# A change to a kernel

A Trainium2 kernel in raw Bass. Each change is traced through the code before it is run; then its result is given, and at the end why.

## The inputs

From the reference program:

~~~python
kernel_name = 'mk_decoder_postln_d2_seqx_r4_30f02d'
~~~

The reference program's inputs, by name, type and shape:

~~~text
x: float32 [8, 256, 512]
ctx_2048: float32 [8, 256, 512]
L0_attn_Wq: float32 [512, 512]
L0_attn_bq: float32 [512]
L0_attn_Wk: float32 [512, 512]
L0_attn_bk: float32 [512]
L0_attn_Wv: float32 [512, 512]
L0_attn_bv: float32 [512]
L0_attn_Wo: float32 [512, 512]
L0_attn_bo: float32 [512]
L0_attn_Wi: float32 [512, 1]
L0_attn_bi: float32 [1]
L0_xattn_time_decay: float32 [512]
L0_xattn_time_first: float32 [512]
L0_ffn_gate_w: float32 [16, 512]
L0_ffn_gate_up_packed: int32 [16, 64, 768]
L0_ffn_gate_up_scales: float32 [16, 4, 768]
L0_ffn_down_packed: int32 [16, 48, 512]
L0_ffn_down_scales: float32 [16, 3, 512]
L0_ffn_shared_gate_up_packed: int32 [64, 768]
L0_ffn_shared_gate_up_scales: float32 [4, 768]
L0_ffn_shared_down_packed: int32 [48, 512]
L0_ffn_shared_down_scales: float32 [3, 512]
L1_attn_Wqkv: float32 [1536, 512]
L1_attn_bqkv: float32 [1536]
L1_attn_Wout: float32 [512, 512]
L1_attn_bout: float32 [512]
L1_xattn_Wq: float32 [512, 512]
L1_xattn_Wk: float32 [512, 512]
L1_xattn_Wv: float32 [512, 512]
L1_ffn_gate_up_packed: int32 [2816, 64]
L1_ffn_gate_up_scales: float16 [4, 2816]
L1_ffn_down_packed: int32 [512, 176]
L1_ffn_down_scales: float16 [11, 512]
~~~

## The kernel

This version passes the check below. Parts that the changes do not touch are left out, as marked.

~~~python
from contextlib import ExitStack
import numpy as np
import concourse.bass as bass
from concourse import mybir
F32 = mybir.dt.float32
F32R = mybir.dt.float32r
F16 = mybir.dt.float16
BF16 = mybir.dt.bfloat16
F8 = mybir.dt.float8e4
I32 = mybir.dt.int32
ALU = mybir.AluOpType
ACT = mybir.ActivationFunctionType
AX = mybir.AxisListType
P = 128
B, S, D = 8, 256, 512
T = B * S
C = D // P
# ... lines 18 to 20 left out
H0, HD0 = 16, 32
KEEP = min(max(1, int(S * 0.2)), S - 1)
MIN_TOKENS = 32
SLOTS = 64
# ... lines 25 to 72 left out
class Chain:
    def __init__(self, eng, sem, base=0):
        self.eng, self.sem, self.base, self.n = eng, sem, base, 0
    def __call__(self, ins):
        self.n += 1
        ins.then_inc(self.sem, 1)
        self.eng.wait_ge(self.sem, self.base + self.n)
# ... lines 80 to 83 left out
def layer_norm(nc, g, src, dst, layer, out_dram=None):
    with ExitStack() as ctx:
        def sb(name, shape, dt=F32):
            return ctx.enter_context(nc.sbuf_tensor(f"{name}_n{layer}", shape, dt))
# ... lines 88 to 99 left out
        def _(pe):
            def mean(t):
                if t >= 2:
                    pe.wait_ge(centred_ready, base + t - 1)
                for c in range(C):
                    mm = pe.matmul(mean_ps[t % 2][:, :], g.const("mean"), tile(src, t)[:, c, :],
# ... lines 106 to 121 left out
        def _(dve):
            def centre(t):
# ... lines 124 to 126 left out
                dve.tensor_tensor(centred[t % 2][:, :, :], tile(src, t), bc(mean_ps[t % 2][:, :], 1, [P, C, TT]),
                                  ALU.subtract).then_inc(centred_ready, 1)
            centre(0)
            for t in range(NT):
# ... lines 131 to 133 left out
                dve.tensor_tensor(tile(dst, t), centred[t % 2][:, :, :], bc(rs[t % 2][:, :], 1, [P, C, TT]),
# ... lines 135 to 153 left out
        def _(sp):
            sp.wait_ge(normed, base + NT)
            if out_dram is not None:
                sp.dma_start(out_dram, dst[:, :, :]).then_inc(g.stored, 16)
                sp.wait_ge(g.stored, g.stored_base + 16)
def sparse_select(nc, g, a):
    with ExitStack() as ctx:
        def sb(name, shape, dt=F32):
            return ctx.enter_context(nc.sbuf_tensor("s_" + name, shape, dt))
        def sem(name):
            return ctx.enter_context(nc.semaphore("s_" + name))
# ... lines 165 to 181 left out
        row_ps = [ctx.enter_context(nc.psum_tensor(f"s_row{i}", [P, 512], F32)) for i in range(2)]
        xsel_ps = [ctx.enter_context(nc.psum_tensor(f"s_xs{i}", [P, 512], F32)) for i in range(2)]
        loaded, weights, wib_ready = sem("loaded"), sem("weights"), sem("wib_ready")
# ... lines 185 to 191 left out
        def _(sp):
# ... lines 193 to 196 left out
            for t in range(NT):
                sp.dma_start(g.xt[:, :, t * TT:(t + 1) * TT], a["xt"][:, :, t * TT:(t + 1) * TT]).then_inc(loaded, 16)
            for dst, src in ((wk[:, :, :], a["wk0"]), (wv[:, :, :], a["wv0"]), (bk[:, :], a["bk0"]), (bv[:, :], a["bv0"])):
                sp.dma_start(dst, src).then_inc(weights, 16)
            with sp.Fori(0, B // 2) as i:
                for u in range(2):
                    sp.wait_ge(gathered, 2 * i + u + 1)
                    sp.dma_start(xtok[u][:, :, :], a["xtok"][:, bass.ds(4 * i + 2 * u, 2), :]).then_inc(tok_loaded[u], 16)
# ... lines 205 to 209 left out
        def _(act):
# ... lines 211 to 214 left out
            with act.Fori(0, B // 2) as i:
                for u in range(2):
                    act.wait_ge(gathered, 2 * i + u + 3)
                    act.activation(xsel[:, :, bass.ds(2 * i + u, 1), :],
                                   xsel_ps[u][:, :].rearrange("p (c o s) -> p c o s", c=C, o=1),
                                   ACT.Copy).then_inc(xsel_copied, 1)
        @block.vector
        def _(dve):
# ... lines 223 to 228 left out
            step(dve.tensor_reduce(own[:, :], sel[:, :, :], AX.X, ALU.add))
# ... lines 230 to 236 left out
            dve.tensor_reduce(n_ge, ge[:, :, :, :].rearrange("p b q j -> p (b q) j"), AX.X, ALU.add)
            step(dve.tensor_reduce(n_gt, gt[:, :, :, :].rearrange("p b q j -> p (b q) j"), AX.X, ALU.add))
# ... lines 239 to 242 left out
            step(dve.tensor_reduce(ties, ge[:, :, :, :].rearrange("p b q j -> p (b q) j"), AX.X, ALU.add))
            step(dve.tensor_tensor(ties, ties, n_gt, ALU.add))
# ... lines 245 to 255 left out
            dve.wait_ge(weights, 64)
            dve.wait_ge(zeroed, 2)
            for m in range(C):
                dve.wait_ge(row_done, 3 + m)
                ps = row_ps[m % 2][:, :].rearrange("p (b s) -> p b s", b=B)
                for j in range(4):
                    r = slice(32 * j, 32 * j + 32)
                    last = dve.scalar_tensor_tensor(g.keys[r, m, :, j * SLOTS:(j + 1) * SLOTS], valid[r, :, 0:SLOTS],
                                                    bk[r, m:m + 1], ps[r, :, :], ALU.mult, ALU.add)
                last.then_inc(row_used, 1)
            for b in range(B):
                dve.wait_ge(row_done, 3 + C + b)
                ps = row_ps[b % 2][:, :].rearrange("p (n two d) -> p n two d", two=2, d=HD0)
                for u in range(2):
                    r = slice(64 * u, 64 * u + 64)
                    last = dve.tensor_copy(g.values[r, b, :, 32 * u:32 * u + 32], ps[r, :, u, :])
                last.then_inc(row_used, 1)
        @block.tensor
        def _(pe):
            pe.wait_ge(wib_ready, 1)
            for t in range(NT):
                for c in range(C):
                    mm = pe.matmul(imp_ps[:, t * TT:(t + 1) * TT], wib[:, c, :], g.xt[:, c, t * TT:(t + 1) * TT],
                                   start=c == 0, stop=c == C - 1)
                mm.then_inc(imp_done, 1)
            pe.wait_ge(sel_ready, 1)
            sel_v = sel[:, :, :].rearrange("p (b q) s -> p b q s", q=2)
            for n in range(2):
                for q in range(2):
                    mm = pe.matmul(row_ps[n][:, :], g.const("ones"), sel_v[:, 4 * n:4 * n + 4, q, :],
                                   start=q == 0, stop=q == 1)
                mm.then_inc(row_done, 1)
            pe.sem_inc(gathered, 2)
            pe.sem_inc(xsel_copied, 2)
            with pe.Fori(0, B // 2) as i:
                for u in range(2):
                    pe.wait_ge(tok_loaded[u], 16 * i + 16)
                    pe.wait_ge(xsel_copied, 2 * i + u + 1)
                    for c in range(C):
                        for q in range(2):
                            mm = pe.matmul(xsel_ps[u][:, c * P:(c + 1) * P], xtok[u][:, q, c * P:(c + 1) * P],
                                           sel[:, bass.ds(4 * i + 2 * u + q, 1), :], start=q == 0, stop=q == 1)
                    mm.then_inc(gathered, 1)
            pe.wait_ge(xsel_copied, B + 2)
            pe.wait_ge(weights, 64)
            for m in range(C):
                pe.wait_ge(row_used, m + 1)
                for c in range(C):
                    mm = pe.matmul(row_ps[m % 2][:, :], wk[:, c, m * P:(m + 1) * P], xsel[:, c, :, 0:SLOTS],
                                   start=c == 0, stop=c == C - 1)
                mm.then_inc(row_done, 1)
            for b in range(B):
                pe.wait_ge(row_used, C + b + 1)
                for c in range(C):
                    pe.matmul(row_ps[b % 2][:, :], xsel[:, c, b, :], wv[:, c, :], start=c == 0, stop=False)
                pe.matmul(row_ps[b % 2][:, :], valid[0:1, b, :], bv[:, :], start=False, stop=True).then_inc(row_done, 1)
def sparse_attention(nc, g, a):
    scale = HD0 ** -0.5
    with ExitStack() as ctx:
        def sb(name, shape, dt=F32):
            return ctx.enter_context(nc.sbuf_tensor("a0_" + name, shape, dt))
        def sem(name):
            return ctx.enter_context(nc.semaphore("a0_" + name))
        def ps(name, shape):
            return ctx.enter_context(nc.psum_tensor("a0_" + name, shape, F32))
        wq = sb("wq", [P, C, D])
        wo = sb("wo", [P, C, D])
        bq = sb("bq", [P, C])
        bo = sb("bo", [P, C])
        q_sb = sb("q", [P, C, S])
        v_sb = sb("v", [P, H0 // 2, 64])
        e_sb = [sb(f"e{i}", [P, H0, SLOTS]) for i in range(2)]
        mx = [sb(f"mx{i}", [P, H0]) for i in range(2)]
        e0 = [sb(f"e0{i}", [P, H0]) for i in range(2)]
        den = [sb(f"den{i}", [P, H0]) for i in range(2)]
        pt = sb("pt", [P, H0 // 2, S])
# ... lines 332 to 422 stand in the diff
                    dve.wait_ge(exped, 2 * b + q + 1)
                    step(dve.tensor_reduce(den[q][:, :], e_sb[q][:, :, :], AX.X, ALU.add))
                    step(dve.scalar_tensor_tensor(den[q][:, :], e0[q][:, :], float(S - SLOTS), den[q][:, :],
                                                  ALU.mult, ALU.add))
# ... lines 427 to 438 stand in the diff
    PIECES = C * (B // BP)
    with ExitStack() as ctx:
        def sb(name, shape, dt=F32):
            return ctx.enter_context(nc.sbuf_tensor("w_" + name, shape, dt))
        def sem(name):
            return ctx.enter_context(nc.semaphore("w_" + name))
        decay = sb("decay", [P, C])
        first = sb("first", [P, C])
        w_dec = sb("w_dec", [P, C])
        w_row = sb("w_row", [P, C, BP, S])
        names = ("pp", "prev", "eb", "kb", "kv", "aa", "bb", "e1", "e2", "num")
        buf = {n: [sb(f"{n}{i}", [P, BP, S]) for i in range(2)] for n in names}
        loaded, w_ready, row_ready = sem("loaded"), sem("w_ready"), sem("row_ready")
        den_ready, logged, inverted = sem("den_ready"), sem("logged"), sem("inverted")
        pp_done, prev_ready, diffs, exps_a, kv_ready, scanned, yexp, done, step_sem, kb_sub, e2v = (
            sem(n) for n in ("pp_done", "prev_ready", "diffs", "exps_a", "kv_ready", "scanned", "yexp", "done", "step",
                             "kb_sub", "e2v"))
        def piece(n):
            c, h = n // (B // BP), n % (B // BP)
            sl = slice(h * BP * S, (h + 1) * BP * S)
            k = g.xt[:, c, sl].rearrange("p (b s) -> p b s", b=BP)
            v = g.aux[:, c, sl].rearrange("p (b s) -> p b s", b=BP)
            return c, k, v
        def flat(x):
            return x[:, :, :].rearrange("p b s -> p (b s)")
        block = ctx.enter_context(nc.Block())
        @block.sync
        def _(sp):
            sp.dma_start(decay[:, :], a["decay"]).then_inc(loaded, 16)
            sp.dma_start(first[:, :], a["first"]).then_inc(loaded, 16)
            sp.dma_start(g.aux[:, :, :], a["ct"]).then_inc(loaded, 16)
        @block.scalar
        def _(act):
            act.wait_ge(loaded, 48)
            act.activation(w_dec[:, :], decay[:, :], ACT.Exp).then_inc(w_ready, 1)
            def early_prev(n):
                i = n % 2
                act.wait_ge(pp_done, n + 1)
                if n >= 2:
                    act.wait_ge(diffs, n - 1)
                act.activation(buf["prev"][i][:, :, 1:S], buf["pp"][i][:, :, 0:S - 1], ACT.Copy).then_inc(prev_ready, 1)
            def early(n):
                i = n % 2
                c, k, v = piece(n)
                if n == 0:
                    early_prev(n)
                act.wait_ge(diffs, n + 1)
                act.activation(buf["eb"][i][:, :, :], buf["eb"][i][:, :, :], ACT.Exp, bias=w_dec[:, c:c + 1])
                act.wait_ge(kb_sub, n + 1)
                act.activation(buf["kb"][i][:, :, :], buf["kb"][i][:, :, :], ACT.Exp).then_inc(exps_a, 1)
                act.activation(buf["e2"][i][:, :, :], buf["e2"][i][:, :, :], ACT.Exp)
                act.activation(buf["e1"][i][:, :, :], buf["e1"][i][:, :, :], ACT.Exp, scale=-1.0).then_inc(yexp, 1)
# ... lines 491 to 520 left out
        def _(dve):
# ... lines 522 to 525 left out
            for c in range(C):
                last = dve.tensor_scalar(w_row[:, c, :, :], w_row[:, c, :, :], w_dec[:, c:c + 1], None, ALU.add)
# ... lines 528 to 530 left out
            def front(n):
# ... lines 532 to 537 left out
                dve.tensor_tensor_scan(flat(buf["pp"][i]), w_row[:, c, :, :].rearrange("p b s -> p (b s)"),
                                       k.rearrange("p b s -> p (b s)"), FAR, ALU.add, ALU.max).then_inc(pp_done, 1)
            def middle(n):
# ... lines 541 to 547 left out
                step(dve.scalar_tensor_tensor(flat(buf["e1"][i]), k.rearrange("p b s -> p (b s)"), first[:, c:c + 1],
                                              flat(buf["prev"][i]), ALU.add, ALU.subtract))
# ... lines 550 to 552 left out
            def scans(n):
                i = n % 2
                dve.wait_ge(exps_a, n + 1)
                dve.tensor_tensor_scan(flat(buf["bb"][i]), flat(buf["eb"][i]), flat(buf["kb"][i]), 0.0, ALU.mult, ALU.add)
                dve.wait_ge(kv_ready, n + 1)
                step(dve.tensor_tensor_scan(flat(buf["aa"][i]), flat(buf["eb"][i]), flat(buf["kv"][i]), 0.0,
                                            ALU.mult, ALU.add))
            def back(n):
# ... lines 561 to 570 left out
                dve.tensor_tensor(t1[:, :, :], t1[:, :, :], num[:, :, :], ALU.add)
                dve.tensor_tensor(t2[:, :, :], t2[:, :, :], e2[:, :, :], ALU.add).then_inc(den_ready, 1)
            def finish(n):
# ... lines 574 to 579 left out
                dve.tensor_tensor(k, k, t1[:, :, :], ALU.add).then_inc(done, 1)
# ... lines 581 to 592 left out
def route(nc, g, a):
    NTOK = T // P
    E = E_ROUTED
    with ExitStack() as ctx:
        def sb(name, shape, dt=F32):
            return ctx.enter_context(nc.sbuf_tensor("r_" + name, shape, dt))
        def sem(name):
            return ctx.enter_context(nc.semaphore("r_" + name))
# ... lines 601 to 621 left out
        def _(pe):
            pe.wait_ge(loaded, 16)
            for t in range(NT):
                for c in range(C):
                    mm = pe.matmul(logit_ps[:, t * TT:(t + 1) * TT], wg[:, c, :], g.xt[:, c, t * TT:(t + 1) * TT],
# ... lines 627 to 638 left out
        def _(act):
            for t in range(NT):
                act.wait_ge(logits, t + 1)
                act.activation(lt[:, t * TT:(t + 1) * TT], logit_ps[:, t * TT:(t + 1) * TT], ACT.Copy).then_inc(copied, 1)
            act.wait_ge(shifted, 1)
            act.activation(p[:, :, :], p[:, :, :], ACT.Exp).then_inc(exped, 1)
            for t in range(NT):
                act.wait_ge(back, t + 1)
                act.activation(ct[:, t * TT:(t + 1) * TT], logit_ps[:, t * TT:(t + 1) * TT], ACT.Copy).then_inc(ct_ready, 1)
        @block.vector
        def _(dve):
# ... lines 650 to 655 left out
            step(dve.tensor_reduce(m[:, :], p[:, :, :], AX.X, ALU.add))
# ... lines 657 to 664 left out
            step(dve.tensor_tensor(big[0][:, :, :, :], big[0][:, :, :, :], big[1][:, :, :, :], ALU.add))
            step(dve.tensor_reduce(rank[:, :, :], big[0][:, :, :, :], AX.X, ALU.add))
            step(dve.tensor_scalar(rank[:, :, :], rank[:, :, :], TOP_K - 0.5, None, ALU.is_lt))
            step(dve.tensor_tensor(p[:, :, :], p[:, :, :], rank[:, :, :], ALU.mult))
            step(dve.tensor_reduce(m[:, :], p[:, :, :], AX.X, ALU.add))
# ... lines 670 to 676 left out
def experts(nc, g, a):
# ... lines 678 to 683 left out
    with ExitStack() as ctx:
        def sb(name, shape, dt=F32):
            return ctx.enter_context(nc.sbuf_tensor(f"x_{name}", shape, dt))
        def sem(name):
            return ctx.enter_context(nc.semaphore("x_" + name))
# ... lines 689 to 713 left out
        def each_tile(eng, output, product, down, between, late=0):
            def tile(tau, e, u, t, first=False):
                for o in range(NO):
                    output(tau, e, u, t, o)
                    if o % 2 == late:
                        if o >= 2:
                            product(tau, t, o // 2 - 1)
                        elif not first:
                            product(tau - 1, (t - 1) % NT, G_I - 1)
                    if not first:
# ... lines 724 to 727 left out
            tile(0, 0, 0, 0, first=True)
            with eng.Fori(0, E_ROUTED // 2) as i:
# ... lines 730 to 744 left out
        def _(sp):
            def raw(e):
                for half in range(2):
                    r = slice(64 * half, 64 * half + 64)
                    sp.dma_start(raw_gu[r, :, :], a["gu"][bass.ds(e, 1)].rearrange("o r g n -> (o r) g n"))\
                      .then_inc(raw_landed, 16)
                    sp.dma_start(raw_d[r, :, :], a["d"][bass.ds(e, 1)].rearrange("o r g n -> (o r) g n"))\
                      .then_inc(raw_landed, 16)
            def scales(e):
                sp.dma_start(w_d[:, :, :].rearrange("p g n -> p (g n)"),
                             a["d_s"][bass.ds(e, 1), :].to_broadcast([P, G_I * N_D])).then_inc(sc_landed, 16)
            def weights_of(tau, t):
                sp.wait_ge(weighted, G_I * tau + G_I)
                sp.dma_start(cmb[t % 2][:, :], g.combine_dram[bass.ds(tau // NT if isinstance(tau, int) else tau_e[0], 1),
# ... lines 759 to 780 left out
            with sp.Fori(0, E_ROUTED - 1) as e:
# ... lines 782 to 785 left out
        def _(pe):
            pe.sem_inc(y_done, Y_CREDIT)
            def output(tau, e, u, t, o):
                G = NO * tau + o
                if t == 0 and o == 0:
                    pe.wait_ge(gu_ready, e + 1)
                if isinstance(e, int) and e == 0 and o == 0:
                    pe.wait_ge(x_ready, t + 1)
                elif t > 0 and o == 0:
                    pe.wait_ge(x_ready, NT)
                col = (o % 2) * I_MOE + (o // 2) * P
                for q in range(G_D):
                    pe.wait_ge(*((ev_dve, 2 * G + q + 1) if q < 2 else (ev_act, 2 * G + q - 1)))
                    out = group_ps[(o * G_D + q) % G_RING]
                    for k, x in enumerate((x_hi, x_lo)):
                        mm = pe.matmul(out[:, :], w_gu[u][:, q, col:col + P], x[:, q, t * TT:(t + 1) * TT],
                                       start=k == 0, stop=k == 1)
                    mm.then_inc(group_done, 1)
# ... lines 804 to 819 left out
            def between(e, u, at):
                if at >= 1:
                    expert_now[0] = e
            each_tile(pe, output, nothing, down, between)
        @block.scalar
        def _(act):
            for t in range(NT):
                cols = slice(t * TT, (t + 1) * TT)
                act.activation(x_hi[:, :, cols], g.xt[:, :, cols], ACT.Copy).then_inc(x_high, 1)
                if t == 0:
                    convert_first = True
            act.sem_inc(ev_act, 2)
            def convert(e, u, groups):
                act.wait_ge(decoded, e + 1)
                act.activation(mark_act[:, :], raw_gu[:, 0, 0:1].bitcast(F32), ACT.Copy)
                act.activation(w_gu[u][:, groups, :], raw_gu[:, groups, :].bitcast(F8), ACT.Copy, scale=FP8_GAIN)\
                   .then_inc(gu_groups, 1)
            def output(tau, e, u, t, o):
                G = NO * tau + o
                k = part_of(t, o)
                if t == 0 and o == 0:
                    act.wait_ge(scales_ready, e + 17)
                act.wait_ge(h_done, G_I * tau + o // 2 + 1)
                for j in range(2):
                    act.wait_ge(group_done, G_D * G + j + 1)
                    act.activation(part[k][j][:, :], group_ps[(o * G_D + j) % G_RING][:, :], ACT.Copy,
                                   scale=s_gu_now[:, u, o, j:j + 1]).then_inc(ev_act, 1)
                if o % 2:
                    act.wait_ge(summed, G)
                    x = part[part_of(t, o - 1)][0]
                    act.activation(x[:, :], x[:, :], ACT.Silu).then_inc(silu_done, 1)
            def product(tau, t, n):
# ... lines 852 to 854 left out
                act.activation(h_hi[t % 2][:, n, :], h[(t * G_I + n) % 2][:, :], ACT.Copy).then_inc(h_high, 1)
            def split_down(e):
                act.wait_ge(wd_ready, e + 1)
                act.wait_ge(y_done, NT * C * e + Y_CREDIT)
                act.activation(d_hi[:, :, :], w_d[:, :, :], ACT.Copy).then_inc(d_high, 1)
            def between(e, u, at):
                if at == 1:
                    split_down(e)
                if at > 2 and more(e):
                    q = int(2 * at) - 5
                    convert(e + 1, 1 - u, slice(q, q + 1))
                if at == NT and more(e):
                    act.wait_ge(gu_groups, G_D * (e + 2))
                    act.sem_inc(gu_ready, 1)
            convert(0, 0, slice(0, G_D))
            act.wait_ge(gu_groups, 1)
            act.sem_inc(gu_ready, 1)
            act.sem_inc(gu_groups, G_D - 1)
            each_tile(act, output, product, nothing, between, late=1)
        @block.gpsimd
        def _(pool):
            pool.sem_inc(weighted, 2 * G_I)
            pool.sem_inc(h_ready, 2)
            def output(tau, e, u, t, o):
                G = NO * tau + o
                x = part[part_of(t, o)]
                pool.wait_ge(ev_dve, 2 * G + 6)
                pool.tensor_tensor(x[0][:, :], x[0][:, :], x[1][:, :], ALU.add).then_inc(summed, 1)
                if o % 2:
                    pool.wait_ge(silu_done, G_I * tau + o // 2 + 1)
                    if o == 1:
                        pool.wait_ge(cmb_landed[t % 2], landed_of(e, t))
                    x = part[part_of(t, o - 1)][0]
                    pool.tensor_tensor(x[:, :], x[:, :], cmb[t % 2][:, :], ALU.mult).then_inc(weighted, 1)
# ... lines 889 to 894 left out
            each_tile(pool, output, product, nothing, nothing)
        @block.vector
        def _(dve):
            steps = 6
            def decode(e):
# ... lines 900 to 902 left out
                dve.sem_inc(decoded, 1)
# ... lines 904 to 912 left out
            def scales_now(e, u):
                dve.tensor_copy(s_gu_now[:, u, :, :], s_gu[:, bass.ds(e, 1), :, :].rearrange("p e o g -> p (e o) g"))\
                   .then_inc(scales_ready, 1)
            def output(tau, e, u, t, o):
                G = NO * tau + o
                k = part_of(t, o)
                if t == 0 and o == 0:
                    dve.wait_ge(scales_ready, e + 17)
                for j in range(2):
                    dve.wait_ge(group_done, G_D * G + j + 3)
                    dve.wait_ge(ev_act, 2 * G + j + 3)
                    x = part[k][j][:, :]
                    dve.scalar_tensor_tensor(x, group_ps[(o * G_D + 2 + j) % G_RING][:, :],
                                             s_gu_now[:, u, o, 2 + j:3 + j], x, ALU.mult, ALU.add).then_inc(ev_dve, 1)
# ... lines 927 to 935 left out
            def down(tau, t, c):
                dve.wait_ge(y_done, C * tau + c + 1 + Y_CREDIT)
                dve.wait_ge(y_added, C * tau + c + 1)
                x = g.xt[:, c, t * TT:(t + 1) * TT]
                dve.tensor_tensor(x, x, y_ps[c % Y_RING][:, :], ALU.add).then_inc(y_added, 1)
            def between(e, u, at):
                if at == 1:
# ... lines 943 to 945 left out
                for at_which, part_of_it in ((1.5, decode), (2, decode_down), (2.5, weigh_down)):
                    if at == at_which and more(e):
                        part_of_it(e + 1)
                if at == NT and more(e):
# ... lines 950 to 954 left out
            dve.sem_inc(ev_dve, 4)
            dve.sem_inc(h_done, 2)
            dve.sem_inc(y_added, Y_RING)
# ... lines 958 to 961 left out
            for t in range(NT):
                cols = slice(t * TT, (t + 1) * TT)
                dve.wait_ge(x_high, t + 1)
                dve.tensor_tensor(x_lo[:, :, cols], g.xt[:, :, cols], x_hi[:, :, cols].bitcast(F32), ALU.subtract)\
                   .then_inc(x_ready, 1)
            dve.wait_ge(x_ready, NT)
            each_tile(dve, output, product, down, between)
LAG = 2
RING = 8
X_RING = 16
def causal_attention(nc, g, a):
    SIDE_AT = {"queries": 0, "keys": 3, "norms": 7, "values": 9, "output": 13}
    FRONT = ("queries", "keys", "norms", "values")
    def use(b, name):
        return 5 * b + (14 if name == "output" else FRONT.index(name))
    LAST_USES = 5 * B
    with ExitStack() as ctx:
        def sb(name, shape, dt=F32):
            return ctx.enter_context(nc.sbuf_tensor("c_" + name, shape, dt))
        def sem(name):
            return ctx.enter_context(nc.semaphore("c_" + name))
        def ps(name, shape):
            return ctx.enter_context(nc.psum_tensor("c_" + name, shape, F32))
        w = {n: sb(n, [P, C, D]) for n in ("wq", "wqr", "wk", "wkr", "wv", "wo")}
        bias = {n: sb(n, [P, C]) for n in ("bq", "bqr", "bk", "bkr", "bo")}
# ... lines 987 to 996 left out
        pt = [sb(f"pt{i}", [P, 3, P]) for i in range(RING)]
        at = [sb(f"at{i}", [P, C, S]) for i in range(2)]
        out_ps, den_ps, work = ps("out_ps", [P, C, S]), ps("den_ps", [P, C, S]), ps("work", [P, C, S])
        work_v = work[:, :, :].rearrange("p (k n) s -> p k (n s)", k=2)
        s_ps = [ps(f"s{i}", [P, 3, P]) for i in range(2)]
        q_loaded, k_loaded, v_loaded, o_loaded = (sem(n + "_loaded") for n in "qkvo")
        (folded, xb_ready, work_done, work_read, normed, kp_ready, s_done, exped, masked, av_done, at_ready, step_sem) = (
            sem(n) for n in ("folded", "xb_ready", "work_done", "work_read", "normed", "kp_ready", "s_done", "exped",
                             "masked", "av_done", "at_ready", "step"))
        block = ctx.enter_context(nc.Block())
        def every_batch(eng, heads):
            heads(0, 0, False, True)
            with eng.Fori(0, B // 2 - 1) as i:
                heads(2 * i + 1, 1, True, True)
                heads(2 * i + 2, 0, True, True)
            heads(B - 1, 1, True, False)
        def sides(h, b, last, following):
            for name in SIDE_AT:
                if SIDE_AT[name] == h:
                    if name == "output":
                        yield name if last else "nothing", b - 1, use(b - 1, name) if following else LAST_USES
                    elif following:
                        yield name, b + 1, use(b + 1, name)
        @block.sync
        def _(sp):
# ... lines 1022 to 1030 left out
            sp.dma_start(w["wo"][:, :, :], a["wo1"]).then_inc(o_loaded, 16)
            sp.dma_start(bias["bo"][:, :], a["bo1"]).then_inc(o_loaded, 16)
        @block.gpsimd
        def _(pool):
            def copy(b, first=False):
                if not first:
                    pool.wait_ge(work_done, use(b - 1, "values") + 1)
                pool.tensor_copy(xb[:, :, :], g.xt[:, :, bass.ts(b, S)]).then_inc(xb_ready, 1)
            def heads(b, i, last, following):
                for h in range(H1):
                    pool.wait_ge(exped, H1 * b + h + 3)
                    diagonal = pt[h % RING][:, 0:3:2, :]
                    pool.tensor_tensor(diagonal, diagonal, bc(g.const("causal"), 1, [P, 2, P]), ALU.mult)\
                        .then_inc(masked, 1)
                    if h == 0 and following:
                        copy(b + 1)
            copy(0, True)
            every_batch(pool, heads)
        @block.tensor
        def _(pe):
# ... lines 1051 to 1055 left out
            def side(name, b, i, n, first=False):
                if not first:
                    pe.wait_ge(work_read, n)
                if name == "nothing":
                    pe.sem_inc(work_done, 1)
                    return
                if name in ("queries", "keys"):
                    mm = project(w["w" + name[0]], lambda c: g.xt[:, c, bass.ts(b, S)])
# ... lines 1064 to 1073 left out
                if name == "output":
                    pe.wait_ge(at_ready, b + 1)
                    mm = project(w["wo"], lambda c: at[i][:, c, :])
                mm.then_inc(work_done, 1)
            def score(b, i, h):
# ... lines 1079 to 1082 left out
                pe.matmul(s_ps[h % 2][:, 0:2, :], kp[c % 2][:, j, 0:P], q_sb[i][:, c, :], start=True, stop=True)
                pe.matmul(s_ps[h % 2][:, 2, :], kp[c % 2][:, j, P:S], q_sb[i][:, c, P:S], start=True, stop=True)\
                  .then_inc(s_done, 1)
            def values(b, i, c, last):
# ... lines 1087 to 1089 left out
                for y in (out_ps, den_ps):
                    for k in range(2):
                        for j in range(4):
                            h = 4 * c + j
                            r = slice(32 * j, 32 * j + 32)
                            x = pt[h % RING]
# ... lines 1096 to 1101 left out
                mm.then_inc(av_done, 4)
            def heads(b, i, last, following):
                for h in range(H1 + LAG):
                    if h < H1:
                        score(b, i, h)
                    for name, of, n in sides(h, b, last, following):
# ... lines 1108 to 1111 left out
            for name in FRONT:
# ... lines 1113 to 1116 left out
                side(name, 0, 0, use(0, name), name == "queries")
            side("nothing", -1, 0, len(FRONT))
            pe.wait_ge(o_loaded, 32)
            every_batch(pe, heads)
            side("output", B - 1, 1, LAST_USES + 1)
        @block.scalar
        def _(act):
            def side(name, b, n, first=False):
                if name in ("queries", "keys"):
                    x, x2, bias_x = (q_raw, sq, bias["bq"]) if name == "queries" else (k_raw, sk, bias["bk"])
                    act.wait_ge(work_done, n + 1)
                    if not first:
# ... lines 1129 to 1136 left out
            def heads(b, i, last, following):
                for h in range(H1):
                    act.wait_ge(s_done, H1 * b + h + 1)
                    act.wait_ge(av_done, H1 * b + h + 1)
                    act.activation(pt[h % RING][:, :, :], s_ps[h % 2][:, :, :], ACT.Exp).then_inc(exped, 1)
                    for name, of, n in sides(h, b, last, following):
                        side(name, of, n)
            act.sem_inc(exped, 2)
# ... lines 1145 to 1147 left out
            every_batch(act, heads)
        @block.vector
        def _(dve):
            def side(name, b, i, n, step, first=False):
                if name == "nothing":
                    dve.wait_ge(work_done, n + 1)
                    dve.sem_inc(work_read, 1)
                if name == "output":
                    dve.wait_ge(work_done, n + 1)
                    for m in range(C):
                        x = g.xt[:, m, bass.ts(b, S)]
                        last = dve.scalar_tensor_tensor(x, work[:, m, :], bias["bo"][:, m:m + 1], x, ALU.add, ALU.add)
                    last.then_inc(work_read, 1)
                if name == "values":
                    dve.wait_ge(work_done, n + 1)
                    dve.tensor_tensor(v_sb[i][:, :, :], work_v, bc(bv[:, :], 1, [P, 2, D]), ALU.add).then_inc(work_read, 1)
                if name == "norms":
# ... lines 1165 to 1167 left out
                    if not first:
# ... lines 1169 to 1173 left out
            def spread(b, c, first=False):
                if not first:
# ... lines 1176 to 1178 left out
            def divide(b, i, c, step):
                pair = slice(c - 1, c + 1)
                dve.wait_ge(av_done, H1 * b + 4 * c + 4 + RING)
                step(dve.reciprocal(at[i][:, pair, :], den_ps[:, pair, :]))
                last = dve.tensor_tensor(at[i][:, pair, :], out_ps[:, pair, :], at[i][:, pair, :], ALU.mult)
                if c == C - 1:
                    last.then_inc(at_ready, 1)
            def heads(b, i, last, following):
                step = Chain(dve, step_sem, base + 4 * b)
                for h in range(H1 + LAG):
# ... lines 1189 to 1192 left out
                    for name, of, n in sides(h, b, last, following):
                        side(name, of, 1 - i, n, step)
                    if h == 12 and following:
                        spread(b + 1, 0)
                    if h == H1 and following:
# ... lines 1198 to 1200 left out
            dve.sem_inc(av_done, RING)
            cos, sin = (bc(rope[:, n, :], 1, [P, C, D]) for n in range(2))
            step = Chain(dve, step_sem)
            for x, landed, count in (("q", q_loaded, 80), ("k", k_loaded, 64)):
# ... lines 1205 to 1210 left out
                dve.tensor_tensor(bx, bx, br, ALU.add)
                step(dve.tensor_tensor(wx, wx, wr, ALU.add))
                dve.sem_inc(folded, 1)
# ... lines 1214 to 1221 left out
            every_batch(dve, heads)
            side("output", B - 1, 1, LAST_USES + 1, step)
def cross_attention(nc, g, a):
    SIDE_AT = {"output": 5, "queries": 8, "keys": 12, "values": 15, "query_norm": 20, "key_norm": 25}
    FRONT = ("queries", "keys", "values", "query_norm", "key_norm")
    def use(b, name):
        return 6 * b + (11 if name == "output" else FRONT.index(name))
    LAST_USE = 6 * B
    with ExitStack() as ctx:
        def sb(name, shape, dt=F32):
            return ctx.enter_context(nc.sbuf_tensor("y_" + name, shape, dt))
        def sem(name):
            return ctx.enter_context(nc.semaphore("y_" + name))
        def ps(name, shape):
            return ctx.enter_context(nc.psum_tensor("y_" + name, shape, F32))
        wq, wk, wv = (sb(n, [P, C, D]) for n in ("wq", "wk", "wv"))
# ... lines 1238 to 1244 left out
        pt = [sb(f"pt{i}", [P, 2, S]) for i in range(X_RING)]
        at = sb("at", [P, C, S])
        out_ps, den_ps = ps("out_ps", [P, C, S]), ps("den_ps", [P, C, S])
        work = ps("work", [P, C, S])
        work_v = work[:, :, :].rearrange("p (k n) s -> p k (n s)", k=2)
        s_ps = ps("s_ps", [P, 2, 2, S])
        q_loaded, k_loaded, v_loaded, ct_loaded = (sem(n + "_loaded") for n in ("q", "k", "v", "ct"))
        (zeroed, cb_ready, work_done, work_read, root_ready, normed, kp_ready, s_done, exped, av_done,
         at_ready, step_sem) = (
            sem(n) for n in ("zeroed", "cb_ready", "work_done", "work_read", "root_ready", "normed",
                             "kp_ready", "s_done", "exped", "av_done", "at_ready", "step"))
        eps = g.const("eps")[:, 1:2]
        block = ctx.enter_context(nc.Block())
        def every_batch(eng, heads):
            heads(0, 0, False, True)
            with eng.Fori(0, B // 2 - 1) as i:
                heads(2 * i + 1, 1, True, True)
                heads(2 * i + 2, 0, True, True)
            heads(B - 1, 1, True, False)
        def sides(h, b, last, following):
            for name in SIDE_AT:
                if SIDE_AT[name] == h:
                    if name == "output" and last:
                        yield name, b - 1
                    if name != "output" and following:
                        yield name, b + 1
        @block.sync
        def _(sp):
            first, rest = slice(0, 2 * S), slice(2 * S, T)
            sp.dma_start(wq[:, :, :], a["wqx"]).then_inc(q_loaded, 16)
            sp.dma_start(g.aux[:, :, first], a["ct"][:, :, first]).then_inc(ct_loaded, 16)
# ... lines 1276 to 1280 left out
        def _(pool):
# ... lines 1282 to 1287 left out
            with pool.Fori(1, B) as b:
                pool.wait_ge(work_done, use(b - 1, "values") + 1)
                pool.tensor_copy(cb[:, :, :], g.aux[:, :, bass.ts(b, S)]).then_inc(cb_ready, 1)
        @block.tensor
        def _(pe):
# ... lines 1293 to 1297 left out
            def side(name, b, n, first=False):
                if not first:
                    pe.wait_ge(work_read, n)
                if name == "queries":
                    mm = project(wq, lambda c: g.xt[:, c, bass.ts(b, S)])
# ... lines 1303 to 1314 left out
                if name == "output":
                    pe.wait_ge(at_ready, b + 1)
                    for m in range(C):
                        mm = pe.matmul(work[:, m, :], g.const("perm"), at[:, m, :], start=True, stop=True)
                mm.then_inc(work_done, 1)
            def score(b, i, h):
# ... lines 1321 to 1324 left out
                for k in range(2):
                    mm = pe.matmul(s_ps[:, h % 2, k, :], kp[c % 2][:, j, k * P:(k + 1) * P], q_sb[i][:, c, :],
                                   start=True, stop=True)
                mm.then_inc(s_done, 1)
            def values(b, i, c, last):
# ... lines 1330 to 1332 left out
                for y in (out_ps, den_ps):
                    for e in range(2):
                        for k in range(2):
                            for j in range(4):
                                pair = 4 * c + j
                                w = vp[i][e][:, k, pair, :, :] if y is out_ps else g.const("den16")[:, 32 * e:32 * e + 32]
                                mm = pe.matmul(y[32 * j:32 * j + 32, c, :], w, pt[(2 * pair + e) % X_RING][:, k, :],
                                               start=e == 0 and k == 0, stop=e == 1 and k == 1,
                                               skip_group_check=True)
                mm.then_inc(av_done, 8)
            def heads(b, i, last, following):
                for h in range(HX + LAG):
                    if h < HX:
                        score(b, i, h)
                    for name, of in sides(h, b, last, following):
                        side(name, of, use(of, name))
                        if name == "queries" and not last:
                            pe.sem_inc(work_done, 1)
# ... lines 1351 to 1353 left out
            for name in FRONT:
                if name in ("queries", "keys", "values"):
                    pe.wait_ge({"queries": q_loaded, "keys": k_loaded, "values": v_loaded}[name], 16)
                side(name, 0, use(0, name), name == "queries")
            every_batch(pe, heads)
            side("output", B - 1, LAST_USE)
        @block.scalar
        def _(act):
            def side(name, b, n, first=False):
                if name in ("queries", "keys"):
                    x, x2, k = (q_raw, sq, 1) if name == "queries" else (k_raw, sk, 2)
                    act.wait_ge(work_done, n + 1)
                    if not first:
                        act.wait_ge(normed, 2 * b - 2 + k)
                    act.activation(x2[:, :, :], work[:, :, :], ACT.Square)
                    act.activation(x[:, :, :], work[:, :, :], ACT.Copy).then_inc(work_read, 1)
# ... lines 1370 to 1375 left out
            def heads(b, i, last, following):
                for h in range(HX):
                    act.wait_ge(s_done, HX * b + h + 1)
                    act.wait_ge(av_done, HX * b + h + 1)
                    act.activation(pt[h % X_RING][:, :, :], s_ps[:, h % 2, :, :], ACT.Exp, scale=HDX ** -0.5)\
                       .then_inc(exped, 1)
                    for name, of in sides(h, b, last, following):
                        side(name, of, use(of, name))
            act.sem_inc(exped, 2)
            for name in FRONT:
                side(name, 0, use(0, name), True)
            act.sem_inc(work_read, 1)
            every_batch(act, heads)
        @block.vector
        def _(dve):
            def side(name, b, i, n, first=False):
                if name == "output":
                    x = g.xt[:, :, bass.ts(b, S)]
                    dve.wait_ge(work_done, n + 1)
                    dve.tensor_tensor(x, work[:, :, :], x, ALU.add).then_inc(work_read, 1)
# ... lines 1396 to 1404 left out
                if name == "key_norm":
                    dve.wait_ge(root_ready, 2 * b + 2)
                    if not first:
# ... lines 1408 to 1410 left out
            def spread(b, c, first=False):
                if not first:
# ... lines 1413 to 1415 left out
            def divide(b, c, step):
                pair = slice(c - 1, c + 1)
                dve.wait_ge(av_done, HX * b + 8 * c + 8 + X_RING)
                step(dve.reciprocal(at[:, pair, :], den_ps[:, pair, :]))
                last = dve.tensor_tensor(at[:, pair, :], out_ps[:, pair, :], at[:, pair, :], ALU.mult)
                if c == C - 1:
                    last.then_inc(at_ready, 1)
            def heads(b, i, last, following):
                step = Chain(dve, step_sem, C // 2 * b)
                for h in range(HX + LAG):
                    for name, of in sides(h, b, last, following):
                        side(name, of, i if name == "output" else 1 - i, use(of, name))
# ... lines 1428 to 1431 left out
                    if h == HX - 1 and following:
# ... lines 1433 to 1435 left out
            dve.sem_inc(av_done, X_RING)
# ... lines 1437 to 1443 left out
def feed_forward(nc, g, a):
    GATE, UP, DOWN, BLOCKS = 0, C, 2 * C, 3 * C
    SLICE = BLOCKS * P
    with ExitStack() as ctx:
        def sb(name, shape, dt=F32):
            return ctx.enter_context(nc.sbuf_tensor("f_" + name, shape, dt))
        def sem(name):
            return ctx.enter_context(nc.semaphore("f_" + name))
        def ps(name, shape):
            return ctx.enter_context(nc.psum_tensor("f_" + name, shape, F32))
# ... lines 1454 to 1460 left out
        at = 0
# ... lines 1462 to 1479 left out
        def wait_past(eng, sem, count):
            if not isinstance(count, int) or count > 0:
                eng.wait_ge(sem, count)
# ... lines 1483 to 1529 left out
        def _(act):
            def split_x(t):
                wait_past(act, gu_done, t * G_F)
                x = g.xt[:, :, bass.ts(t, TT)]
                act.activation(x_hi[:, :, :], x, ACT.Copy).then_inc(x_high, 1)
                act.activation(x_b[:, :, :], x, ACT.Copy).then_inc(x_high, 1)
            def split_w(n):
                act.wait_ge(w_ready, n + 1)
                act.activation(w_hi[:, n, :, :].rearrange("p b n -> p (b n)"), w32[n % 2], ACT.Copy).then_inc(w_high, 1)
            def copy_y(t):
                act.wait_ge(h_used, (t + 1) * G_F)
                act.activation(g.aux[:, :, bass.ts(t, TT)], y_ps[:, :, :], ACT.Copy).then_inc(y_copied, 1)
            def tile(t, first):
# ... lines 1543 to 1545 left out
                for n in range(G_F):
# ... lines 1547 to 1553 left out
                    act.activation(h_hi[k][:, :], h[k][:, :], ACT.Copy).then_inc(h_high, 1)
# ... lines 1555 to 1599 left out
def rms_residual(nc, g, a):
    with ExitStack() as ctx:
        def sb(name, shape, dt=F32):
            return [ctx.enter_context(nc.sbuf_tensor(f"z_{name}{i}", shape, dt)) for i in range(2)]
        def sem(name):
            return ctx.enter_context(nc.semaphore("z_" + name))
# ... lines 1606 to 1646 left out
def decoder(nc, a, out, stop=99):
    with ExitStack() as ctx:
        g = Shared()
        g.xt = ctx.enter_context(nc.sbuf_tensor("residual", [P, C, T], F32))
# ... lines 1651 to 1663 left out
        def with_aux(n, stage):
            with nc.sbuf_tensor(f"aux{n}", [P, C, T], F32) as g.aux:
# ... lines 1666 to 1679 left out
        if stop < len(plan):
            with nc.Block() as block:
                @block.sync
                def _(sp):
                    sp.dma_start(out, g.xt[:, :, :]).then_inc(g.stored, 16)
# ... lines 1685 to 1763 left out
~~~

## The check

Each version is built for the chip and then run in the instruction-level simulator with its race detector on. The run must end, and the outputs must be finite and agree with the reference within bounds. A version can fail by a data race, a semaphore race, a deadlock, NaN or inf, wrong values, a read of memory that it has not written, or a refusal by the build. The simulator fills memory that was never written with NaN and refuses most reads of bytes that still belong to an earlier tile. The race detector takes semaphore waits and drains, with what follows from them, as order. Queue order serves between TensorE's matmuls and transposes, except in the row-tile case below; on another engine it does not order a compute instruction's write after an earlier compute instruction's read, whatever the distance. It also counts as data races, when nothing orders them, two engines on one PSUM bank and 32-partition quadrant, reads included; two matmuls from different row tiles of one tiling mode into one bank and quadrant; and two Pool instructions in which different Q7 cores both read or both write the same 16 partitions, the cores being counted from each operand's start partition. A wait on an engine's compute instruction covers its earlier compute instructions. Most reads of SBUF or PSUM bytes last written under another tensor's name are refused, padding included.

## Change 1, to the kernel above

~~~diff
--- before.py
+++ after.py
@@ -332,91 +332,121 @@
         at = sb("at", [P, C, S])
         head_ps = ps("head", [P, C, S])
         s_ps = [ps(f"s{i}", [P, H0, SLOTS]) for i in range(2)]
-        pt_ps = ps("pt_ps", [P, H0 // 2, P])
-        o_ps = s_ps[0][:, :, :].rearrange("p h s -> p (h s)").rearrange("p (c q) -> p c q", c=C)
+        spare = ps("spare", [P, H0 // 2, P])
+        o_ps = spare[:, :, :].rearrange("p (c k) s -> p c (k s)", c=C)
+        t_ps = [spare[:, :, :], s_ps[0][:, :, :].rearrange("p (n two) s -> p n (two s)", two=2)]
         weights = sem("weights")
         q_done, q_copied, s_done, shifted, exped, p_ready = (sem(n) for n in ("q_done", "q_copied", "s_done", "shifted", "exped", "p_ready"))
         t_done, t_copied, v_copied, av_done, av_copied, o_done, added, step_sem = (
             sem(n) for n in ("t_done", "t_copied", "v_copied", "av_done", "av_copied", "o_done", "added", "step"))
         block = ctx.enter_context(nc.Block())
+        def every_batch(eng, batch):
+            batch(0, False, True)
+            with eng.Fori(1, B - 1) as b:
+                batch(b, True, True)
+            batch(B - 1, True, False)
         @block.sync
         def _(sp):
-            for dst, src in ((wq[:, :, :], a["wq0"]), (wo[:, :, :], a["wo0"]), (bq[:, :], a["bq0"]), (bo[:, :], a["bo0"])):
+            for dst, src in ((wq[:, :, :], a["wq0"]), (bq[:, :], a["bq0"]), (wo[:, :, :], a["wo0"]), (bo[:, :], a["bo0"])):
                 sp.dma_start(dst, src).then_inc(weights, 16)
         @block.gpsimd
         def _(pool):
-            with pool.Fori(0, B) as b:
-                pool.wait_ge(av_done, b + 1)
+            def batch(b, last, following):
+                if last:
+                    pool.wait_ge(av_done, b)
                 pool.tensor_copy(v_sb[:, :, :].rearrange("p n d -> p (n d)"),
                                  g.values[:, bass.ds(b, 1), :, :].rearrange("p b n d -> p (b n d)"))\
                     .then_inc(v_copied, 1)
+            every_batch(pool, batch)
         @block.tensor
         def _(pe):
-            pe.wait_ge(weights, 64)
-            pe.sem_inc(av_done, 1)
-            with pe.Fori(0, B) as b:
-                pe.wait_ge(av_copied, b + 1)
+            def queries(b, first=False):
+                if not first:
+                    pe.wait_ge(av_copied, b - 1)
                 for m in range(C):
                     for c in range(C):
                         mm = pe.matmul(head_ps[:, m, :], wq[:, c, m * P:(m + 1) * P], g.xt[:, c, bass.ts(b, S)],
                                        start=c == 0, stop=c == C - 1)
                 mm.then_inc(q_done, 1)
+            def output(b):
+                pe.wait_ge(av_copied, b + 1)
+                for m in range(C):
+                    for c in range(C):
+                        mm = pe.matmul(o_ps[:, m, :], wo[:, c, m * P:(m + 1) * P], at[:, c, :],
+                                       start=c == 0, stop=c == C - 1)
+                mm.then_inc(o_done, 1)
+            def batch(b, last, following):
                 pe.wait_ge(q_copied, b + 1)
-                pe.wait_ge(added, b + 1)
                 for q in range(2):
                     for c in range(C):
                         mm = pe.matmul(s_ps[q][:, 4 * c:4 * c + 4, :], q_sb[:, c, q * P:(q + 1) * P],
                                        g.keys[:, c, bass.ds(b, 1), :], start=True, stop=True)
                     mm.then_inc(s_done, 1)
+                if last:
+                    output(b - 1)
+                if following:
+                    queries(b + 1, not last)
                 for q in range(2):
                     pe.wait_ge(p_ready, 2 * b + q + 1)
-                    pe.wait_ge(t_copied, 2 * b + q + 1)
+                    if last and q == 0:
+                        pe.wait_ge(added, b)
                     for n in range(H0 // 2):
-                        mm = pe.transpose(pt_ps[:, n, :], e_sb[q][:, 2 * n:2 * n + 2, :].rearrange("p h s -> p (h s)"),
+                        mm = pe.transpose(t_ps[q][:, n, :], e_sb[q][:, 2 * n:2 * n + 2, :].rearrange("p h s -> p (h s)"),
                                           g.const("ident"))
                     mm.then_inc(t_done, 1)
-                pe.wait_ge(t_copied, 2 * b + 3)
+                pe.wait_ge(t_copied, 2 * b + 2)
                 pe.wait_ge(v_copied, b + 1)
+                if following:
+                    pe.wait_ge(q_copied, b + 2)
                 for n in range(H0 // 2):
                     r = 64 * (n % 2)
                     mm = pe.matmul(head_ps[r:r + 64, n // 2, :], v_sb[:, n, :], pt[:, n, :], start=True, stop=True)
                 mm.then_inc(av_done, 1)
-                pe.wait_ge(av_copied, b + 2)
-                for m in range(C):
-                    for c in range(C):
-                        mm = pe.matmul(o_ps[:, m, :], wo[:, c, m * P:(m + 1) * P], at[:, c, :],
-                                       start=c == 0, stop=c == C - 1)
-                mm.then_inc(o_done, 1)
+            pe.wait_ge(weights, 64)
+            queries(0, True)
+            every_batch(pe, batch)
+            output(B - 1)
         @block.scalar
         def _(act):
-            act.wait_ge(weights, 64)
-            act.sem_inc(av_copied, 1)
-            act.sem_inc(t_copied, 1)
-            with act.Fori(0, B) as b:
+            def queries(b):
                 act.wait_ge(q_done, b + 1)
                 for m in range(C):
                     last = act.activation(q_sb[:, m, :], head_ps[:, m, :], ACT.Identity, bias=bq[:, m:m + 1])
                 last.then_inc(q_copied, 1)
+            def batch(b, last, following):
                 for q in range(2):
                     act.wait_ge(shifted, 2 * b + q + 1)
                     act.activation(e0[q][:, :], mx[q][:, :], ACT.Exp, scale=-scale)
                     act.activation(e_sb[q][:, :, :], e_sb[q][:, :, :], ACT.Exp, scale=scale).then_inc(exped, 1)
+                if following:
+                    queries(b + 1)
                 for q in range(2):
                     act.wait_ge(t_done, 2 * b + q + 1)
-                    act.activation(pt[:, :, q * P:(q + 1) * P], pt_ps[:, :, :], ACT.Copy).then_inc(t_copied, 1)
-                act.wait_ge(av_done, b + 2)
+                    act.activation(pt[:, :, q * P:(q + 1) * P], t_ps[q], ACT.Copy).then_inc(t_copied, 1)
+                act.wait_ge(av_done, b + 1)
+                if last:
+                    act.wait_ge(o_done, b)
                 act.activation(at[:, :, :], head_ps[:, :, :], ACT.Copy).then_inc(av_copied, 1)
+            act.wait_ge(weights, 64)
+            queries(0)
+            every_batch(act, batch)
         @block.vector
         def _(dve):
-            dve.wait_ge(weights, 64)
-            dve.sem_inc(added, 1)
             steps = 2 * 2 + 2 * 3
-            with dve.Fori(0, B) as b:
+            def add(b):
+                dve.wait_ge(o_done, b + 1)
+                for m in range(C):
+                    x = g.xt[:, m, bass.ts(b, S)]
+                    last = dve.scalar_tensor_tensor(x, o_ps[:, m, :], bo[:, m:m + 1], x, ALU.add, ALU.add)
+                last.then_inc(added, 1)
+            def batch(b, last, following):
                 step = Chain(dve, step_sem, b * steps)
                 for q in range(2):
                     dve.wait_ge(s_done, 2 * b + q + 1)
                     step(dve.tensor_reduce(mx[q][:, :], s_ps[q][:, :, :], AX.X, ALU.max))
                     step(dve.tensor_scalar(mx[q][:, :], mx[q][:, :], 0.0, None, ALU.max))
+                    if last:
+                        dve.wait_ge(t_done, 2 * b + q - 1)
                     dve.tensor_tensor(e_sb[q][:, :, :], s_ps[q][:, :, :], bc(mx[q][:, :], 2, [P, H0, SLOTS]),
                                       ALU.subtract).then_inc(shifted, 1)
                 for q in range(2):
@@ -427,12 +457,12 @@
                     step(dve.reciprocal(den[q][:, :], den[q][:, :]))
                     dve.tensor_tensor(e_sb[q][:, :, :], e_sb[q][:, :, :], bc(den[q][:, :], 2, [P, H0, SLOTS]),
                                       ALU.mult).then_inc(p_ready, 1)
+                    if last and q == 0:
+                        add(b - 1)
                 assert step.n == steps
-                dve.wait_ge(o_done, b + 1)
-                for m in range(C):
-                    x = g.xt[:, m, bass.ts(b, S)]
-                    last = dve.scalar_tensor_tensor(x, o_ps[:, m, :], bo[:, m:m + 1], x, ALU.add, ALU.add)
-                last.then_inc(added, 1)
+            dve.wait_ge(weights, 64)
+            every_batch(dve, batch)
+            add(B - 1)
 def wkv(nc, g, a):
     FAR = -1e38
     BP = 4
~~~

### Trace

1. Hunks in order.
- PSUM names: `pt_ps` becomes `spare`; `o_ps` moves from `s_ps[0]` to `spare`; `t_ps[0]` is `spare`, `t_ps[1]` is `s_ps[0]`.
- `every_batch`: batch 0, `Fori(1, B - 1)` (b = 1..6), batch 7.
- sync: order of the four weight DMAs.
- pool: wait on `av_done` is skipped for batch 0, otherwise `b`.
- PE: `queries(b+1)` and `output(b-1)` run inside batch b; `sem_inc` credits are dropped; `t_copied`, `q_copied`, `added` waits are recounted.
- ACT: `queries(b+1)` goes between the exps and the copies; an `o_done` wait guards `at`.
- DVE: a `t_done` wait comes before the `e_sb` write; `add(b-1)` follows the q = 0 `p_ready`; the last add is outside.

2. Space and shapes. `head` is 4·256·4 = 4096 bytes, each `s_ps` is 16·64·4 = 4096, and `spare` is 8·128·4 = 4096. That is four tensors of two banks, 16384 bytes, exactly the PSUM partition and the same as before. `o_ps` is [P, 4, 256] and `t_ps[1]` is [P, 8, 128], both contiguous groupings. Every matmul output stays inside one 2 KiB bank (256 or 128 columns). Both views keep their tensor's own name for write and read.

3. Does a parameter get overwritten? `batch(b, last, following)` on ACT and DVE tests `last`, while `last = act.activation(...)` and `last = dve.scalar_tensor_tensor(...)` sit in `queries` and `add`, which are separate functions. The flags survive.

4. Batch 0 on PE. `queries(0, True)` writes `head`, q_done = 1. ACT copies, q_copied = 1. PE waits `q_copied` 1, then scores, s_done = 2. `queries(1, True)` has no wait of its own, but the `q_copied` 1 wait has already covered ACT's read of `head`. q_done = 2. Transposes for q = 0 go to `spare` after p_ready 1; for q = 1 to `s_ps[0]` after p_ready 2. Then `t_copied` 2, `v_copied` 1 and `q_copied` 2 precede the AV matmuls into `head`, so ACT's `queries(1)` read is finished. av_done = 1, av_copied = 1.

5. Batch 1 on PE. Scores overwrite `s_ps[0]`. Was its last reader ACT's copy of `t_ps[1]`? Yes, and `t_copied` 2 was waited in batch 0. `s_ps[1]` was last read by DVE's subtract, which precedes p_ready 2. `output(0)` waits `av_copied` 1 and overwrites `spare`, whose ACT read is inside `t_copied` 2. `queries(2)` waits `av_copied` 2 − 1 = 1, which is the copy of batch 0's `head`. Then PE waits p_ready 3, and `added` 1 protects `spare` from DVE's `add(0)` before the transposes. In general `added` = b after `add(b-1)`.

6. Middle and end. For b = 4: output(3) waits av_copied 4, queries(5) waits 4, transposes wait added 4, AV waits t_copied 10, v_copied 5, q_copied 6. For b = 7 there is no `q_copied` wait because no `queries(8)` exists; `output(6)` already waited av_copied 7, so `head` is free. Final `output(7)` waits av_copied 8; `spare` had its ACT read covered by t_copied 16 and its DVE read by added 7. `add(7)` waits o_done 8.

7. Could two engines meet in `s_ps[0]` within a batch? DVE reads it for the max and the subtract at q = 0. PE's q = 1 transposes wait p_ready 2b+2, which lies behind both reads. ACT reads it only after t_done 2b+2, and DVE touches it next only after the next s_done, behind `t_copied`. During `add(b-1)` the `spare` banks are read by DVE alone: ACT's copy of them needs t_done 2b+1, which needs added b.

8. `q_sb`: ACT's `queries(b+1)` overwrites it in batch b while the scores of b may be reading? The wait `q_done` b+2 is raised by matmuls issued after those scores, and the Trainium skill's TensorE page states that matmuls complete in program order. That read is finished.

9. `pt`: ACT waited `av_done` b in batch b−1 before going on, so the AV reads are complete. `at`: written in batch b after `o_done` b, raised by `output(b-1)`; batch 0 has no earlier reader. `v_sb`: pool waits av_done b, PE waits v_copied b+1; the first trip is unguarded with nothing in flight.

10. DVE reuse, where the old per-batch `o_done` wait is gone. `e_sb[q]` is written after t_done 2b+q−1: for b = 1 that is 1 and 2, precisely batch 0's transposes. `mx[q]` is rewritten before that wait; its ACT reader is under exped 2(b−1)+q+1, already waited, and its DVE reader (the subtract) raised `shifted`, which ACT awaited before that exp. `den[q]` was last read by the multiply that raised p_ready; PE awaited it before t_done, so DVE's t_done wait covers the write in the next batch. `e0[q]` is rewritten by ACT after `shifted` of batch b, later than DVE's read of it.

11. Residual: `add(b-1)` writes `g.xt` slice b−1 while PE may read slice b+1 through `bass.ts(b, S)`. These are disjoint; the queries of b−1 precede o_done b. Each query uses its own slice before its own addition, so the values agree.

12. Credits and chain. Dropping the credits shifts `av_copied`, `t_copied`, `av_done` and `added` down by one, and every wait above uses the lower count. Each of these has a single incrementing engine. `Chain` base is 10·b; `add` takes no step, so `step.n` = 4 + 6 = 10 holds. `weights` reaches 64 only with all four loads, so their new order is harmless.

13. Deadlock? In batch b PE needs q_copied b+1 and av_copied b, both from ACT's batch b−1. ACT's exps need DVE's shifted, which needs s_done and old t_done. ACT's `queries(b+1)` needs q_done, issued before PE's p_ready wait. DVE's `add(b-1)` needs o_done b, issued before PE's added wait. ACT's `o_done` b is also earlier. No cycle forms; the last batch only removes waits.

14. PSUM flags: every group runs whole with its own start before the next begins, so clearing a bank's bits breaks no open sum. AV outputs on partitions 0–63 and 64–127 use full-height operands, hence one row tile.

15. No fault was found. The riskiest access is the transpose into `spare`, shared with the output projection; `pe.wait_ge(added, b)` and `pe.wait_ge(t_copied, 2 * b + 2)` close it. The next is the unguarded `queries(1, True)`, closed by `pe.wait_ge(q_copied, b + 1)`. The forecast is a pass.

Verdict before the run: it passes the check (chance of passing: 92 in 100).

### Result

The version passed the check.

## Why change 1 passed

A near version deadlocked:

~~~text
DeadlockException: Deadlock detected!
simulate(): machine quiescent with 12 timeline(s) still parked — deadlock:
  Core 0: ACT waits for PE, PE waits for ACT.
  The program has branches, so an instruction said to be still to come may never run.
  Core 0: ACT is stuck at I-758 (Activation, kernel.py:414): a0_q_done (Sem123) is 2 and must be >= 3. PE I-600 (Matmult, kernel.py:368) would add 1, but comes 19 instructions after I-13774, where PE is stuck.
[cut]
~~~

From that version to this one:

~~~diff
--- before.py
+++ after.py
@@ -363,5 +363,5 @@
             def queries(b, first=False):
                 if not first:
-                    pe.wait_ge(av_copied, b)
+                    pe.wait_ge(av_copied, b - 1)
                 for m in range(C):
                     for c in range(C):
~~~

The riskiest spot is `head_ps`. It holds the queries of batch b+1 and then the attention output of batch b, and both pass through ACT. During batch b, PE calls `queries(b + 1, not last)`. Inside, the parameter is b+1, so `pe.wait_ge(av_copied, b - 1)` asks for b copies: those of batches 0 to b-1. ACT has raised the last of them at the end of batch b-1. That is enough, because batch b's AV matmuls are issued later on PE, behind `pe.wait_ge(q_copied, b + 2)`, when ACT has emptied the new queries from the same banks.

The near version waited for `av_copied` one higher. In batch 1, `queries(2)` then asked for 2. The second copy follows batch 1's AV matmuls, which PE issues only after `queries(2)`. ACT meanwhile sat in its own `queries(2)`: the message shows `a0_q_done` at 2, needing 3, with the Matmult that would add 1 standing 19 instructions after the place where PE is stuck. The part of the message shown does not print PE's wait, but the one differing line fixes it. Batch 0 escapes because `not last` makes `first` true there. The rule comes from the code: a wait may not ask for an increment that depends on an instruction issued after it on the same queue.

The trace in hindsight. The forecast was right. Step 13 decided it by finding no cycle, and step 5 gave the number that matters: `queries(2)` waits for "av_copied 2 − 1 = 1", already reached in batch 0. The near run confirms that a demand of 2 at that place hangs. Recounted for b = 4, step 6 holds: `av_copied` 4, `added` 4, `t_copied` 10, `v_copied` 5, `q_copied` 6. Step 13 did not list the `q_copied` b+2 wait; ACT raises it in batch b, from `q_done` b+2, before its `t_done` waits, so it closes too. The pass settles, for the simulator, the reuse of `spare`, `s_ps[0]`, `e_sb` and `at` in steps 5 to 10. A run on a chip is not run.

To carry over. When a pipelined rewrite calls a stage for batch b+1 inside batch b, substitute the shifted argument into every wait, and check that the demanded increment depends only on instructions issued earlier on the waiting queue while still covering the last reader of the shared banks.
